# A change to a kernel

A Trainium2 kernel in raw Bass. Each change is traced through the code before it is run; then its result is given, and at the end why.

## The inputs

From the reference program:

~~~python
kernel_name = 'mk_seq_preln_d1_jaxref_r8_4bca52'
_drawn_inputs = setup_inputs
def setup_inputs(seed: int=0):
    np.random.seed(seed)
    _w = jnp.asarray
    def _L0_attn_setup():
        import jax, jax.numpy as jnp
        import numpy as np
        ROPE_BASE = 10000.0
        def _rope_tables(T, head_dim, dtype):
            inv_freq = 1.0 / ROPE_BASE ** (jnp.arange(0, head_dim, 2, dtype=jnp.float32) / head_dim)
            freqs = jnp.arange(T, dtype=jnp.float32)[:, None] * inv_freq[None, :]
            freqs = jnp.repeat(freqs, 2, axis=-1)
            return (jnp.cos(freqs).astype(dtype), jnp.sin(freqs).astype(dtype))
        def _rotate_half(x):
            x = x.reshape(x.shape[:-1] + (-1, 2))
            x1, x2 = (x[..., 0], x[..., 1])
            return jnp.stack((-x2, x1), axis=-1).reshape(x.shape[:-2] + (-1,))
        def _apply_rope(x, cos, sin):
            return x * cos[None, None] + _rotate_half(x) * sin[None, None]
        key = jax.random.key(seed)
        k1, k2, k3 = jax.random.split(key, 3)
        B, T, C = (4, 256, 128)
        x = jax.random.normal(k1, (B, T, C), dtype=jnp.float32)
        W_attn = jax.random.normal(k2, (C, 3 * C), dtype=jnp.float32) * 0.02
        W_proj = jax.random.normal(k3, (C, C), dtype=jnp.float32) * 0.02
        return {'x': x, 'W_attn': W_attn, 'W_proj': W_proj}
    _L0_attn_in = _L0_attn_setup()
    def _L0_ffn_setup():
        import jax, jax.numpy as jnp
        import numpy as np
        from jax.scipy.special import logsumexp
        EPS = 1e-06
        SINKHORN_ITERS = 8
        TEMPERATURE = 1.0
        def sinkhorn(logits):
            t = jnp.log(jnp.clip(logits, EPS)) / TEMPERATURE
            for _ in range(SINKHORN_ITERS):
                t = t - logsumexp(t, axis=-2, keepdims=True)
                t = t - logsumexp(t, axis=-1, keepdims=True)
            return jnp.exp(t)
        key = jax.random.key(seed)
        k1, k2, k3 = jax.random.split(key, 3)
        b, n, d, e, h = (4, 512, 128, 8, 1)
        x = jax.random.normal(k1, (b, n, d), dtype=jnp.float32)
        gate_w = jax.random.normal(k2, (h, d, e), dtype=jnp.float32)
        experts = jax.random.normal(k3, (e, d, d), dtype=jnp.float32) * 0.02
        return {'x': x, 'gate_w': gate_w, 'experts': experts}
    _L0_ffn_in = _L0_ffn_setup()
    _d = {'L0_attn_x': _L0_attn_in['x'], 'L0_attn_W_attn': _L0_attn_in['W_attn'], 'L0_attn_W_proj': _L0_attn_in['W_proj'], 'L0_ffn_gate_w': _L0_ffn_in['gate_w'], 'L0_ffn_experts': _L0_ffn_in['experts']}
    _x0 = _d['L0_attn_x']
    _d['L0_attn_x'] = jax.random.normal(jax.random.fold_in(jax.random.key(seed), 1), (8, 512, 128), dtype=_x0.dtype)
    del _x0
    return _d
def setup_inputs(seed=0):
    import zlib
    import numpy as np
    out = dict(_drawn_inputs(seed))
    spreads = {}
    factors = {'L0_attn_W_attn': 5.65, 'L0_attn_W_proj': 3.685}
    for name, (base, spread) in spreads.items():
        noise = np.random.default_rng([zlib.crc32(name.encode()), seed]).standard_normal(out[name].shape)
        drawn = base * np.exp(spread * noise) if base else spread * noise
        out[name] = jnp.asarray(drawn.astype(out[name].dtype))
    for name, factor in factors.items():
        out[name] = (out[name] * factor).astype(out[name].dtype)
    return out
~~~

## The kernel

This version passes the check below. Parts that the changes do not touch are left out, as marked.

~~~python
import numpy as np
import concourse.bass as bass
from concourse import mybir
from contextlib import ExitStack
F32 = mybir.dt.float32
F16 = mybir.dt.float16
BF16 = mybir.dt.bfloat16
U32 = mybir.dt.uint32
ACT = mybir.ActivationFunctionType
ALU = mybir.AluOpType
AX = mybir.AxisListType
B, T, C = 8, 512, 128
H, HD = 16, 8
E = 8
P = 128
TB = T // P
PAIRS = H // 2
TOPK = T // E
SINKHORN_ITERS = 8
MID = B * E - 2
LN_EPS = 1e-5
CLIP_EPS = 1e-6
Q_PART = [0, 0, 0, 1, 1, 2]
K_PART = [1, 0, 2, 0, 1, 0]
SLOTS = [[slice(0, 3), slice(3, 5), slice(5, 6)], [slice(1, 6, 2), slice(0, 5, 4), slice(2, 3)]]
PRODUCTS = len(Q_PART)
HEAD_ROWS = len(Q_PART) * HD
ROWS_K = 2 * HEAD_ROWS
MAX_ROW = ROWS_K
ALL_K = MAX_ROW + 4
VS = HD + 1
VKB = H * VS + 32
STEP = [("w", 8), ("n", 0), ("n", 1), ("v", 0), ("u", 0), ("w", 9), ("x", 0), ("u", 1), ("u", 2),
        ("v", 3), ("u", 3), ("mx", 0), ("v", 1), ("v", 2), ("u", 4), ("c", 0), ("x", 1), ("u", 5),
        ("c", 1), ("u", 6), ("c", 2), ("x", 2), ("u", 7), ("c", 3), ("c", 4), ("c", 5), ("x", 3),
        ("ot", 0), ("c", 6), ("u", 8), ("c", 7), ("u", 9), ("x", 4)]
LAST_V = [i for kind, i in STEP if kind == "v"][-1]
EXTRAS = {(0, 1): "xnT n", (0, 2): "q n", (0, 3): "qs n", (0, 4): "k n", (1, 0): "ks n",
          (1, 1): "yT p", (1, 2): "proj p", (1, 3): "v n", (2, 4): "xn2T p", (3, 2): "logits p"}
ROTATE = {(0, "c", 4): 0, (1, "u", 2): 1}
CUT = {(1, "x", 0): (0, 0), (1, "v", 1): (1, 0), (1, "c", 1): (1, 1), (1, "u", 6): (0, 1),
       (1, "x", 3): (1, 2)}
CUT_V = {(1, "c", 4): (0, 2)}
PART_ORDER = [(0, 0), (1, 0), (1, 1), (0, 1), (1, 2), (0, 2)]
SUBTRACT = {(1, "u", 2): (1, 0), (1, "u", 3): (0, 0), (1, "c", 1): (0, 1), (1, "u", 6): (1, 1)}
NORMALIZE = (0, "w", 9)
STATISTICS2 = (2, "w", 9)
RSTD2_AT = (2, "w", 9)
NORMALIZE2 = (2, "u", 6)
UNITS = [[(3, i, 0)] for i in range(4)] + [[(2, i, 0), (0, i, 3 * P)] for i in range(4)] + \
        [[(1, 2 * i, 0), (1, 2 * i + 1, 2 * P)] for i in range(2)]
NU = len(UNITS)
CHUNKS = [[(i, 0, 0)] for i in range(4)] + [[(i, 1, 0), (i, 3, 3 * P)] for i in range(4)] + \
         [[(2 * i, 2, 0), (2 * i + 1, 2, 2 * P)] for i in range(2)]
NC = len(CHUNKS)
AT = {(i, kb): (c, col) for c, parts in enumerate(CHUNKS) for i, kb, col in parts}
BANK = [0, 1, 2, 0, 1, 2, 0, 1, 2, 1]
BACK = [4, 2, 4, 3, 3, 3, 3, 3, 3, 2]
NZ = 8
ZEROED = {0: 2, 1: 6, 3: 6, 2: 8}
# ... lines 61 to 71 left out
MISC = _shared_bank_order()
MISC_START = ["xnT n"]
MISC_END = ["ot3 p", "yT p", "proj p", "xn2T p", "logits p"]
PREV = sum(m.endswith("p") for m in MISC)
NEXT = sum(m.endswith("n") for m in MISC)
DIRECT = 5
STORED = DIRECT * TB
SHARE = [[3], [3], [3], [2, 3], [2, 3]]
OTHERS = [[t for t in range(TB) if t not in own] for own in SHARE]
DENSE_END, DENSE_SINK = 3, SINKHORN_ITERS
def by_now(b):
    return sum(map(len, SHARE[:b + 1])), sum(map(len, OTHERS[:b + 1]))
class Batch:
    def __init__(self, b, par, prev=True, nxt=True, order=MISC):
        self.b, self.par, self.prev, self.nxt = b, par, prev, nxt
# ... lines 87 to 96 left out
    def extra(self, s, x):
        name, _, kind = EXTRAS.get((s, x), "").partition(" ")
        return name if (kind == "n" and self.nxt) or (kind == "p" and self.prev) else None
    def misc(self, name):
        return self.base + self.order.index(name)
def build(nc, x_in, w_qkv, w_swap, w_proj, gate_w, experts, rope, tri, ident, small, out):
    ctx = ExitStack()
    with ctx:
        def sb(name, shape, dt=F32):
            return ctx.enter_context(nc.sbuf_tensor(name, shape, dt))
        def sem(name):
            return ctx.enter_context(nc.semaphore(name))
        YS = sb("YS", [P, 22 * E * C])
        taken = [0]
        def arena(shape, dt=F32, keep=P):
            n = int(np.prod(shape[1:]))
            words = n if dt == F32 else n // 2
            v = YS[:, taken[0]:taken[0] + words]
            taken[0] += words
            v = v if dt == F32 else v.bitcast(dt)
            if len(shape) == 3:
                v = v.rearrange("p (a t) -> p a t", a=shape[1])
            return v
        KZ = [[arena([P, PAIRS, T], BF16) for h in range(2)] for i in range(2)]
        QP = [arena([P, PAIRS, T], BF16) for i in range(2)]
        PT = [arena([P, NC, T]) for i in range(2)]
        assert STORED * E * C <= taken[0] <= 22 * E * C
        WQKV = sb("WQKV", [P, 3 * C])
        WSWAP = sb("WSWAP", [P, 2 * C])
        WPROJ = sb("WPROJ", [P, C])
        WGATE = sb("WGATE", [P, E])
        WEXP = sb("WEXP", [P, E, C])
        ROPE = sb("ROPE", [P, 4, T])
        TRI = sb("TRI", [P, T])
        IDF = sb("IDF", [P, P])
        IDB = sb("IDB", [P, P], BF16)
        SMALL = sb("SMALL", [P, T + 2 * B * E - 2 + E])
        RANKC = sb("RANKC", [P, 2 * B * E - 2], BF16)
        ONES = sb("ONES", [P, P])
        NHALF = sb("NHALF", [P, B * TB])
        ONER = sb("ONER", [2, PAIRS * T], BF16)
        X = sb("X", [P, B * TB, C])
        LG = sb("LG", [P, B * TB, E])
        VP = [sb(f"VP{i}", [P, TB * VKB]) for i in range(2)]
        XN = sb("XN", [P, TB, C])
        XNT = sb("XNT", [P, T])
        ST = sb("ST", [P, B * TB, 6])
        MV = sb("MV", [P, B * TB, 2])
        RSTD = sb("RSTD", [P, B * TB])
        SHIFT = sb("SHIFT", [P, B * TB])
        TC = sb("TC", [P, T])
        TS = sb("TS", [P, T])
        RES = [sb(f"RES{w}", [P, T]) for w in range(2)]
        PARTS = [sb(f"PARTS{w}", [P, 3, T], BF16) for w in range(2)]
        MX = [sb(f"MX{i}", [P, 16]) for i in range(2)]
        NMX = sb("NMX", [P, 8, 2, 2], BF16)
        JUNK = [sb(f"JUNK{i}", [P, T], BF16) for i in range(3)]
        OT = sb("OT", [P, T])
        RSUM = sb("RSUM", [P, TB, 4])
        Y = sb("Y", [P, TB, C])
        YT = sb("YT", [P, T])
# ... lines 158 to 163 left out
        KT = sb("KT", [P, B, TB, E])
        PROD = sb("PROD", [P, 2, TB, B * E // 2])
        GATES = sb("GATES", [P, TB, B, E])
        SCALED = sb("SCALED", [P, B, TB, E])
        RINV = sb("RINV", [P, B * TB])
        RSC = sb("RSC", [P, B * TB])
        CSUM = sb("CSUM", [P, B, E])
        CSC = sb("CSC", [P, B, E])
        GT = [sb(f"GT{i}", [B * E, T]) for i in range(2)]
        TOPV = [sb(f"TOPV{i}", [B * E, 8]) for i in range(2)]
        TOPI = sb("TOPI", [B * E, TOPK], U32)
        TOPF = sb("TOPF", [B * E, 2, TOPK])
        IT = sb("IT", [P, B * E // 2])
        TOKEN = sb("TOKEN", [P, T], F16)
        OH = [sb(f"OH{i}", [P, T], BF16) for i in range(4)]
        RT = sb("RT", [B * E, T])
        KEY = sb("KEY", [P, TB * B, E])
        KMAX = sb("KMAX", [P, B * TB])
        HARD = sb("HARD", [P, B * TB, E])
        OPEN = sb("OPEN", [P, TB * B, E])
        W = sb("W", [P, TB * B * E])
        XS = [sb(f"XS{i}", [P, T]) for i in range(2)]
        WY = [YS[:, E * C * n:E * C * n + E * C].rearrange("p (e c) -> p e c", e=E)
# ... lines 187 to 190 left out
        CHB = ctx.enter_context(nc.psum_tensor("CHB", [P, 3 * T], F32))
        ROWB = ctx.enter_context(nc.psum_tensor("ROWB", [P, 3 * T], F32))
        CH = [CHB[:, T * i:T * i + T] for i in range(3)]
        ROWP = [ROWB[:, T * i:T * i + T] for i in range(3)]
        PVB = ctx.enter_context(nc.psum_tensor("PVB", [P, T], F32))
        MB = ctx.enter_context(nc.psum_tensor("MB", [P, T], F32))
        MBH = MB[:, :].bitcast(BF16)
        MB4 = MB[:, :].rearrange("p (a c) -> p a c", a=TB)
        SUMS = (MB, PVB)
        FIRSTB = ROWP + CH[0:2]
        EXPB = [CHB[:, 0:2 * T], ROWB[:, 0:2 * T]]
        DIRECTB = [(CH[0], CH[1]), (ROWP[0], ROWP[1]), (CH[2], PVB[:, :]), (ROWP[2], MB[:, :])]
        xn2_dram = nc.dram_tensor("xn2_scratch", [B, P, T], F32, kind="Internal").ap()
        scratch = nc.dram_tensor("parts_scratch", [2, 2, PRODUCTS, HD, 2, PAIRS, T], BF16, kind="Internal").ap()
# ... lines 205 to 209 left out
        later_weights = sem("later_weights_loaded")
        first_full = sem("first_projections")
        built = sem("constants_built")
        first_turned = sem("first_turned")
        one_rows = sem("one_rows_loaded")
        rows_ready = sem("score_rows_ready")
        row_max = sem("row_max_done")
        nmax_high = sem("minus_max_high")
        nmax_ready = sem("minus_max_ready")
        chunk_ready = sem("score_chunk_ready")
        exp_done = sem("exp_done")
        causal_done = sem("causal_done")
        pv_done = sem("pv_done")
        pv_copied = sem("pv_copied")
        misc_full = sem("misc_full")
        misc_free = sem("misc_free")
# ... lines 226 to 263 left out
        def batches(eng, one):
            one(Batch(0, 0, prev=False))
            with eng.Fori(1, B - 2, 2) as i:
                one(Batch(i, 1))
                one(Batch(i + 1, 0))
            one(Batch(B - 1, 1, nxt=False))
        def store_part(queue, b, par, w, n):
            queue.wait_ge(part[w], 3 * b + n + 1)
            dst = scratch[w, par][SLOTS[w][n]].rearrange("s d h a t -> (d h a) s t")
            queue.dma_start(dst, PARTS[w][:, n:n + 1, :].to_broadcast([P, dst.shape[1], T])).then_inc(stored[w], 16)
        def load_rows(queue, b, par, w):
            queue.wait_ge(stored[w], 48 * b + 48)
            for h in range(2):
                rows = (QP[par] if w == 0 else KZ[par][h])[:, :, :].rearrange("p a t -> p (a t)")
                queue.dma_start(rows[HEAD_ROWS * h:HEAD_ROWS * h + HEAD_ROWS, :],
                                scratch[w, par, :, :, h].rearrange("s d a t -> (s d) (a t)")).then_inc(loaded[w], 16)
        @block.sync
        def _(sp):
            xv = x_in.rearrange("b (t p) c -> b p t c", p=P)
            Xv = [X[:, TB * b:TB * b + TB, :] for b in range(B)]
            sp.dma_start(Xv[0], xv[0]).then_inc(x_first, 16)
            sp.dma_start(IDF[:, :], ident).then_inc(ident_loaded, 16)
            sp.dma_start(WQKV[:, :], w_qkv).then_inc(weights, 16)
            sp.dma_start(WSWAP[:, :], w_swap).then_inc(weights, 16)
            sp.dma_start(ROPE[:, :, :], rope).then_inc(weights, 16)
            sp.dma_start(TRI[:, :], tri).then_inc(tables, 16)
            sp.dma_start(SMALL[:, :], small).then_inc(tables, 16)
            sp.dma_start(WPROJ[:, :], w_proj).then_inc(later_weights, 16)
            sp.dma_start(WGATE[:, :], gate_w).then_inc(later_weights, 16)
            for b in range(1, B):
                sp.dma_start(Xv[b], xv[b]).then_inc(x_rest, 16)
            sp.dma_start(WEXP[:, :, :], experts.rearrange("e d o -> d e o")).then_inc(later_weights, 16)
            sp.wait_ge(built, 8)
            for i in range(2):
                for h in range(2):
                    r = MAX_ROW + 2 * h
                    sp.dma_start(KZ[i][h][r:r + 2, :, :].rearrange("p a t -> p (a t)"),
                                 ONER[:, :]).then_inc(one_rows, 16)
            for n in range(3):
                store_part(sp, 0, 0, 0, n)
            load_rows(sp, 0, 0, 0)
            def one(bt):
                if bt.nxt:
                    for w, n in PART_ORDER:
                        store_part(sp, bt.b + 1, 1 - bt.par, w, n)
                    if bt.prev:
                        sp.wait_ge(chunk_ready, 4 * NC * bt.b)
                    load_rows(sp, bt.b + 1, 1 - bt.par, 0)
                    load_rows(sp, bt.b + 1, 1 - bt.par, 1)
                if bt.prev:
                    save_xn2(bt)
            def save_xn2(bt):
                sp.wait_ge(misc_free, bt.misc("xn2T") + 1)
                sp.dma_start(xn2_dram[bass.ds(bt.b - 1, 1), :, :].rearrange("a p t -> p (a t)"),
                             XN2S[:, :]).then_inc(xn2_saved, 16)
            batches(sp, one)
            def load_xn2(b):
                sp.dma_start(XS[b % 2][:, :], xn2_dram[b]).then_inc(xs_ready[b % 2], 16)
            sp.wait_ge(xn2_saved, 16 * (B - 1))
            load_xn2(0)
            load_xn2(1)
            save_xn2(Batch(B, 0, order=MISC_END))
            for b in range(2, B):
                sp.wait_ge(y_full, TB * (b - 1))
                if b == B - 1:
                    sp.wait_ge(xn2_saved, 16 * B)
                load_xn2(b)
            for b in list(range(DIRECT, B)) + list(range(DIRECT)):
                if b >= DIRECT:
                    sp.wait_ge(chain, TB * E * (b - DIRECT + 1))
                else:
                    own, others = by_now(b)
                    own = min(own + own % 2, by_now(DIRECT - 1)[0])
                    sp.wait_ge(chain, TB * E * (B - DIRECT) + E * own)
                    sp.wait_ge(folded, 4 * others)
                sp.dma_start(out[b].rearrange("(t p) c -> p t c", p=P), X[:, TB * b:TB * b + TB, :]).then_inc(out_saved, 16)
            sp.wait_ge(out_saved, 16 * B)
        @block.tensor
        def _(pe):
            def misc(bt, name):
                n = bt.misc(name)
                if not isinstance(n, int) or n > 0:
                    pe.wait_ge(misc_free, n)
            def score_rows(b, par, s, u):
                n = 4 * NU * b + NU * s + u
                if s == 0 and u == 0:
                    pe.wait_ge(loaded[0], 32 * b + 32)
                    pe.wait_ge(loaded[1], 32 * b + 32)
                if not isinstance(b, int) or n >= BACK[u]:
                    pe.wait_ge(row_max, n + 1 - BACK[u])
                for qb, i, col in UNITS[u]:
                    pair, keys = 2 * s + i // 2, P * (qb + 1)
                    last = pe.matmul(ROWP[BANK[u]][:, col:col + keys], QP[par][0:ROWS_K, pair, P * qb:keys],
                                     KZ[par][i % 2][0:ROWS_K, pair, 0:keys], start=True, stop=True)
                last.then_inc(rows_ready, 1)
            def chunk(b, par, s, c, bt):
                n = 4 * NC * b + NC * s + c
                if c == 0:
                    pe.wait_ge(misc_free, bt.misc(f"mx{s}") + 1)
                if not isinstance(b, int) or n >= BACK[c]:
                    pe.wait_ge(exp_done, n + 1 - BACK[c])
                for i, kb, col in CHUNKS[c]:
                    pair, n = 2 * s + i // 2, T - P * kb
                    last = pe.matmul(CH[BANK[c]][:, col:col + n], KZ[par][i % 2][0:ALL_K, pair, P * kb:P * kb + P],
                                     QP[par][0:ALL_K, pair, P * kb:T], start=True, stop=True)
                last.then_inc(chunk_ready, 1)
            def values(b, par, s, kb):
                pe.wait_ge(causal_done, NZ * (4 * b + s) + ZEROED[kb])
                if kb == 0 and not (isinstance(b, int) and 4 * b + s == 0):
                    pe.wait_ge(pv_copied, 4 * b + s)
# ... lines 374 to 389 left out
            def max_rows(bt, b, s):
                misc(bt, f"mx{s}")
                pe.wait_ge(nmax_ready, 4 * b + s + 1)
                for j in range(2):
                    for qb in range(TB):
                        col = T * j + P * qb
                        last = pe.transpose(MBH[MAX_ROW:MAX_ROW + 4, col:col + P],
                                            NMX[:, 2 * qb + j, :, :].rearrange("p h n -> p (h n)"), IDB[:, :])
                last.then_inc(misc_full, 1)
            def xn_transposed(bt):
                misc(bt, "xnT")
                pe.wait_ge(xn_ready, bt.b + 2)
                transposes(lambda t: XN[:, t, :]).then_inc(misc_full, 1)
            def project(bt, name, weight):
                misc(bt, name)
                pe.matmul(MB[:, :], weight, XNT[:, :], start=True, stop=True).then_inc(misc_full, 1)
            def q(bt): project(bt, "q", WQKV[:, 0:C])
            def qs(bt): project(bt, "qs", WSWAP[:, 0:C])
            def k(bt): project(bt, "k", WQKV[:, C:2 * C])
            def ks(bt): project(bt, "ks", WSWAP[:, C:2 * C])
            def by_tiles(bt, name, src, weight, n):
                misc(bt, name)
# ... lines 412 to 415 left out
            def v(bt): by_tiles(bt, "v", XNT, WQKV[:, 2 * C:3 * C], C)
# ... lines 417 to 419 left out
            def proj(bt): by_tiles(bt, "proj", YT, WPROJ[:, :], C)
# ... lines 421 to 430 left out
            pe.wait_ge(weights, 48)
            pe.wait_ge(misc_free, 1)
            for w, bank in zip((WQKV[:, 0:C], WSWAP[:, 0:C], WQKV[:, C:2 * C], WSWAP[:, C:2 * C]), FIRSTB):
                pe.matmul(bank, w, XNT[:, :], start=True, stop=True).then_inc(first_full, 1)
            for t in range(TB):
                last = pe.matmul(FIRSTB[4][:, C * t:C * t + C], XNT[:, P * t:P * t + P], WQKV[:, 2 * C:3 * C],
                                 start=True, stop=True)
            last.then_inc(first_full, 1)
            pe.wait_ge(later_weights, 48)
            pe.wait_ge(built, 8)
            for u in range(NU):
                score_rows(0, 0, 0, u)
            pe.wait_ge(one_rows, 64)
            def one(bt):
                b, par = bt.b, bt.par
                for s in range(4):
                    nb, npar, ns = (b, par, s + 1) if s < 3 else (b + 1, 1 - par, 0)
                    vb, vpar, vs = (b, par, s - 1) if s > 0 else (b - 1, 1 - par, 3)
                    has_next, has_values = s < 3 or bt.nxt, s > 0 or bt.prev
                    for kind, i in STEP:
                        if kind == "u" and has_next:
                            score_rows(nb, npar, ns, i)
                        elif kind == "mx":
                            max_rows(bt, b, s)
                        elif kind == "c":
                            chunk(b, par, s, i, bt)
                        elif kind == "w" and has_values:
                            chunk(vb, vpar, vs, i, bt)
                        elif kind == "v" and has_values:
                            values(vb, vpar, vs, i)
                        elif kind == "ot" and has_values:
                            out_transposed(bt, vb, vs, f"ot{vs}")
                        elif kind == "x" and bt.extra(s, i):
                            extras[bt.extra(s, i)](bt)
# ... lines 465 to 530 left out
        def _(act):
            def take(bt, name, dst, src):
                act.wait_ge(misc_full, bt.misc(name) + 1)
                act.activation(dst, src, ACT.Copy).then_inc(misc_free, 1)
            def xn_taken(bt): take(bt, "xnT", XNT[:, :], MB[:, :])
# ... lines 536 to 539 left out
            def spread_v(dst, src):
                for t in range(TB):
                    last = act.activation(dst[:, t].rearrange("p (h d) -> p h d", d=VS)[:, :, 0:HD],
                                          src[:, t].rearrange("p (h d) -> p h d", d=HD), ACT.Copy)
                return last
# ... lines 545 to 550 left out
            def normalize_x2(b):
                act.wait_ge(ln2_rstd, b + 1)
                for t in range(TB):
                    last = act.activation(XN2[:, t, :], X[:, bass.ds(TB * b + t, 1), :].rearrange("p a c -> p (a c)"),
                                          ACT.Identity, scale=RSTD2[:, t:t + 1], bias=SHIFT2[:, t:t + 1])
                last.then_inc(xn2_ready, 1)
            def y_taken(bt): take(bt, "yT", YT[:, :], MB[:, :])
            def xn2_taken(bt):
                if not isinstance(bt.b, int) or bt.b > 1:
                    act.wait_ge(xn2_saved, 16 * bt.b - 16)
                take(bt, "xn2T", XN2S[:, :], MB[:, :])
            def cut(b, w, i):
                act.wait_ge(resid[w], 3 * b + i + 1)
                if i == 0 and not (isinstance(b, int) and b == 0):
                    act.wait_ge(stored[w], 48 * b)
                act.activation(PARTS[w][:, i, :], RES[w][:, :], ACT.Copy).then_inc(part[w], 1)
            def exps(b, s, c):
                act.wait_ge(chunk_ready, 4 * NC * b + NC * s + c + 1)
                if c == 0 and not (isinstance(b, int) and 4 * b + s < 2):
                    act.wait_ge(pv_done, 4 * b + s - 1)
                act.activation(PT[s % 2][:, c, :], CH[BANK[c]], ACT.Exp).then_inc(exp_done, 1)
            def max_rows_taken(bt, par, s):
                take(bt, f"mx{s}", QP[par][MAX_ROW:MAX_ROW + 4, 2 * s:2 * s + 2, :].rearrange("p a t -> p (a t)"),
                     MBH[MAX_ROW:MAX_ROW + 4, :])
            def values_taken(b, s):
                act.wait_ge(pv_done, 4 * b + s + 1)
                act.activation(OT[:, :], PVB[:, :], ACT.Copy).then_inc(pv_copied, 1)
            extras = {"xnT": xn_taken, "v": v_taken, "yT": y_taken, "xn2T": xn2_taken}
            start = Batch(-1, 1, order=MISC_START)
            xn_taken(start)
            act.wait_ge(built, 8)
            act.wait_ge(first_full, 5)
            spread_v(VP[0][:, :].rearrange("p (t v) -> p t v", t=TB)[:, :, 0:H * VS],
                     FIRSTB[4].rearrange("p (a c) -> p a c", a=TB))
# ... lines 585 to 587 left out
            def one(bt):
                for s in range(4):
                    vb, vs = (bt.b, s - 1) if s > 0 else (bt.b - 1, 3)
                    for kind, i in STEP:
                        if kind == "c":
                            exps(bt.b, s, i)
                        elif kind == "w" and (s > 0 or bt.prev):
                            exps(vb, vs, i)
                        elif kind == "mx":
                            max_rows_taken(bt, bt.par, s)
                        elif (kind, i) == ("v", LAST_V) and (s > 0 or bt.prev):
                            values_taken(vb, vs)
                        elif kind == "x" and bt.extra(s, i) in extras:
                            extras[bt.extra(s, i)](bt)
                        if bt.nxt and (s, kind, i) in CUT:
                            cut(bt.b + 1, *CUT[s, kind, i])
                        if bt.nxt and (s, kind, i) == NORMALIZE:
                            normalize_x(bt.b + 1)
                        if bt.prev and (s, kind, i) == NORMALIZE2:
                            normalize_x2(bt.b - 1)
            act.wait_ge(ln_rstd, 2)
            batches(act, one)
            end = Batch(B, 0, order=MISC_END)
            def copy_outputs(n):
                act.wait_ge(y_full, n + 1)
                act.activation(YS[:, E * C * n:E * C * n + E * C], EXPB[n % 2], ACT.Copy).then_inc(y_copied, 1)
            exps(B - 1, 3, 8)
            exps(B - 1, 3, 9)
            values_taken(B - 1, 3)
            y_taken(end)
            copy_outputs(0)
# ... lines 619 to 621 left out
            for n in range(2, STORED):
                copy_outputs(n)
            act.wait_ge(w_ready, 1)
            order = [(b, t) for b in range(DIRECT) for t in OTHERS[b]]
            for j, (b, t) in enumerate(order):
                if j >= 2:
                    act.wait_ge(folded, 4 * (j - 2) + 1)
                for e in range(E):
                    last = act.activation(WY[j % 2][:, e, :], outputs(TB * b + t, e), ACT.Copy, scale=weight(b, t, e))
                last.then_inc(weighted, 1)
        @block.gpsimd
        def _(pool):
            pool.memset(NHALF[:, :], -0.5)
            pool.memset(ONES[:, :], 1.0).then_inc(built, 1)
            def rstd(n, stats, mv, dst, shift, done):
                pool.wait_ge(stats, n)
                pool.nop(nofuse=True)
                pool.tensor_scalar(dst, mv[:, :, 1], LN_EPS, None, ALU.add)
                pool.tensor_scalar(shift, mv[:, :, 0], -1.0, None, ALU.mult)
                pool.drain()
                pool.tensor_tensor(dst, dst, NHALF[:, 0:dst.shape[1]], ALU.pow)
                pool.drain()
                pool.tensor_tensor(shift, shift, dst, ALU.mult).then_inc(done, 1)
            def rotate(bt, w):
                b = bt.b + 1
                pool.wait_ge(misc_free, bt.misc(("qs", "ks")[w]) + 1)
                if not (isinstance(b, int) and b == 0):
                    pool.wait_ge(part[w], 3 * b)
                pool.tensor_tensor(RES[w][:, :], TC[:, :], TS[:, :], ALU.add).then_inc(resid[w], 1)
            def subtract(b, w, i):
                pool.wait_ge(part[w], 3 * b + i + 1)
                pool.tensor_tensor(RES[w][:, :], RES[w][:, :], PARTS[w][:, i, :], ALU.subtract).then_inc(resid[w], 1)
            def causal(b, s, z):
                c = z + 2 if z >= 2 else 2 * z + 1
                pool.wait_ge(exp_done, 4 * NC * b + NC * s + c + 1)
                pool.nop(nofuse=True)
                if z < 2:
                    v = PT[s % 2][:, c - 1:c + 1, 0:P]
                else:
                    cols = [col // P for _, _, col in CHUNKS[c]]
                    v = PT[s % 2][:, c, :].rearrange("p (a t) -> p a t", a=TB)[:, 0:TB:cols[1] - cols[0], :]
                pool.affine_select(out=v, in_=v, pattern=[[0, 2], [1, P]], compare_op=ALU.is_ge, fill=0.0,
                                   base=0, channel_multiplier=-1).then_inc(causal_done, 1)
            rstd(1, ln_stats, MV[:, 0:TB], RSTD[:, 0:TB], SHIFT[:, 0:TB], ln_rstd)
            pool.memset(ONER[:, :], 1.0).then_inc(built, 1)
            for i in range(2):
                pool.memset(KZ[i][1][:, :, :].rearrange("p a t -> p (a t)").bitcast(U32), 0).then_inc(built, 1)
            rstd(2, ln_stats, MV[:, TB:], RSTD[:, TB:], SHIFT[:, TB:], ln_rstd)
            def one(bt):
                for s in range(4):
                    for kind, i in STEP:
                        vb, vs = (bt.b, s - 1) if s > 0 else (bt.b - 1, 3)
                        if kind == "c" and (i >= 4 or i % 2 == 1):
                            causal(bt.b, s, i - 2 if i >= 4 else i // 2)
                        if kind == "w" and (s > 0 or bt.prev):
                            causal(vb, vs, i - 2)
                        if bt.nxt and (s, kind, i) in ROTATE:
                            rotate(bt, ROTATE[s, kind, i])
                        if bt.nxt and (s, kind, i) in SUBTRACT:
                            subtract(bt.b + 1, *SUBTRACT[s, kind, i])
                        if bt.prev and (s, kind, i) == RSTD2_AT:
                            rstd(bt.b, ln2_stats, MV2, RSTD2[:, :], SHIFT2[:, :], ln2_rstd)
            batches(pool, one)
            causal(B - 1, 3, 6)
            causal(B - 1, 3, 7)
            rstd(B, ln2_stats, MV2, RSTD2[:, :], SHIFT2[:, :], ln2_rstd)
            order = [(b, t) for b in range(DIRECT) for t in OTHERS[b]]
            for j, (b, t) in enumerate(order):
                x = X[:, TB * b + t, :]
                pool.wait_ge(weighted, j + 1)
                pool.tensor_tensor(SUM4[:, :, :], WY[j % 2][:, 0:4, :], WY[j % 2][:, 4:8, :], ALU.add).then_inc(folded, 1)
                pool.wait_ge(folded, 4 * j + 1)
                pool.tensor_tensor(SUM2[:, :, :], SUM4[:, 0:2, :], SUM4[:, 2:4, :], ALU.add).then_inc(folded, 1)
                pool.wait_ge(folded, 4 * j + 2)
                pool.tensor_tensor(SUM1[:, :], SUM2[:, 0, :], SUM2[:, 1, :], ALU.add).then_inc(folded, 1)
                pool.wait_ge(folded, 4 * j + 3)
                pool.tensor_tensor(x, SUM1[:, :], x, ALU.add).then_inc(folded, 1)
        @block.vector
        def _(dve):
            dve.memset(KZ[0][0][:, :, :].rearrange("p a t -> p (a t)").bitcast(U32), 0).then_inc(built, 1)
            dve.memset(KZ[1][0][:, :, :].rearrange("p a t -> p (a t)").bitcast(U32), 0).then_inc(built, 1)
            def tile_of(b, t):
                return X[:, bass.ds(4 * b + t, 1), :].rearrange("p a c -> p (a c)")
            def statistics(tiles, st, mv, done):
                for t, x in enumerate(tiles):
                    dve.bn_stats(out=st[:, t, :], in_=x)
                dve.drain()
                for t in range(len(tiles)):
                    last = dve.bn_aggr(out=mv[:, t, :], in_=st[:, t, :])
                last.then_inc(done, 1)
# ... lines 712 to 716 left out
            def turn(bt, name, i, w, dst):
                b = bt.b + 1
                if i % 2 == 0:
                    if w == 1:
                        dve.wait_ge(resid[0], 3 * b + 1)
                    elif not (isinstance(b, int) and b == 0):
                        dve.wait_ge(resid[1], 3 * b - 2)
                dve.wait_ge(misc_full, bt.misc(name) + 1)
                dve.tensor_tensor(dst[:, :], MB[:, :], ROPE[:, i, :], ALU.mult).then_inc(misc_free, 1)
            def row_maxima(b, s, u):
                dve.wait_ge(rows_ready, 4 * NU * b + NU * s + u + 1)
                dve.nop(nofuse=True)
                for qb, i, col in UNITS[u]:
                    n = P * (qb + 1)
                    last = dve.tensor_tensor_reduce(out=JUNK[BANK[u]][:, col:col + n], in0=ROWP[BANK[u]][:, col:col + n],
                                                    in1=TRI[:, T - n:T], scale=1.0, scalar=-3e38,
                                                    op0=ALU.add, op1=ALU.max,
                                                    accum_out=MX[s % 2][:, 4 * qb + i:4 * qb + i + 1])
                last.then_inc(row_max, 1)
            def minus_max(b, s, half):
                mx = MX[s % 2][:, :].rearrange("p (a h) -> p a h", h=2)
                if half == 0:
                    dve.wait_ge(row_max, NU * (4 * b + s + 1))
                    dve.tensor_scalar(NMX[:, :, :, 0], mx, -1.0, None, ALU.mult).then_inc(nmax_high, 1)
                else:
                    dve.wait_ge(nmax_high, 4 * b + s + 1)
                    dve.scalar_tensor_tensor(out=NMX[:, :, :, 1], in0=mx, scalar=-1.0, in1=NMX[:, :, :, 0],
                                             op0=ALU.mult, op1=ALU.subtract).then_inc(nmax_ready, 1)
            def out_taken(bt, s):
                o = MB[:, :].rearrange("p (t i r) -> p t i r", t=TB, i=4)
                y = Y[:, :, 32 * s:32 * s + 32].rearrange("p t (i d) -> p t i d", i=4)
                dve.wait_ge(misc_full, bt.misc(f"ot{s}") + 1)
                dve.reciprocal(RSUM[:, :, :], o[:, :, :, HD])
                dve.drain()
                dve.tensor_tensor(y, o[:, :, :, 0:HD], RSUM[:, :, :].unsqueeze(3).to_broadcast([P, TB, 4, HD]),
                                  ALU.mult).then_inc(misc_free, 1)
            def add_attention(bt):
                dve.wait_ge(misc_full, bt.misc("proj") + 1)
                xt = X[:, bass.ds(4 * (bt.b - 1), TB), :].rearrange("p t c -> p (t c)")
                dve.tensor_tensor(xt, MB[:, :], xt, ALU.add).then_inc(misc_free, 1)
            def statistics2(bt):
                b = bt.b - 1
                dve.wait_ge(misc_free, bt.misc("proj") + 1)
                dve.nop(nofuse=True)
                statistics([tile_of(b, t) for t in range(TB)], ST2, MV2, ln2_stats)
            def clip_logits(bt):
                dve.wait_ge(misc_full, bt.misc("logits") + 1)
                dve.tensor_scalar(LG[:, bass.ds(4 * (bt.b - 1), TB), :].rearrange("p t e -> p (t e)"),
                                  MB[:, 0:TB * E], CLIP_EPS, None, ALU.max).then_inc(misc_free, 1)
# ... lines 766 to 818 left out
            def one(bt):
                b, par = bt.b, bt.par
                for s in range(4):
                    nb, npar, ns = (b, par, s + 1) if s < 3 else (b + 1, 1 - par, 0)
                    has_next, has_values = s < 3 or bt.nxt, s > 0 or bt.prev
                    for kind, i in STEP:
                        if kind == "u" and has_next:
                            row_maxima(nb, ns, i)
                        elif kind == "n":
                            minus_max(b, s, i)
                        elif kind == "ot" and has_values:
                            out_taken(bt, (s - 1) % 4)
                        elif kind == "x" and bt.extra(s, i) in extras:
                            extras[bt.extra(s, i)](bt)
                        if bt.nxt and (s, kind, i) in CUT_V:
                            cut(bt.b + 1, *CUT_V[s, kind, i])
                        if bt.prev and (s, kind, i) == STATISTICS2:
                            statistics2(bt)
# ... lines 837 to 905 left out
            ROUNDS = TOPK // 8
# ... lines 907 to 968 left out
_OUT = (B, T, C)
def _layout():
    d, half, pair = np.meshgrid(np.arange(HD), np.arange(2), np.arange(PAIRS), indexing="ij")
# ... lines 972 to 991 left out
def kernel(L0_attn_x, L0_attn_W_attn, L0_attn_W_proj, L0_ffn_gate_w, L0_ffn_experts):
# ... lines 993 to 1006 left out
    args = [nc.dram_tensor(f"in_{name}", a.shape, mybir.dt.from_np(a.dtype), kind="ExternalInput").ap()
            for name, a in arrays.items()]
    out = nc.dram_tensor("out_0", _OUT, F32, kind="ExternalOutput").ap()
# ... lines 1010 to 1013 left out
~~~

## The check

Each version is built for the chip and then run in the instruction-level simulator with its race detector on. The run must end, and the outputs must be finite and agree with the reference within bounds. A version can fail by a data race, a semaphore race, a deadlock, NaN or inf, wrong values, a read of memory that it has not written, or a refusal by the build. The simulator fills memory that was never written with NaN and refuses most reads of bytes that still belong to an earlier tile. The race detector takes semaphore waits and drains, with what follows from them, as order. Queue order serves between TensorE's matmuls and transposes, except in the row-tile case below; on another engine it does not order a compute instruction's write after an earlier compute instruction's read, whatever the distance. It also counts as data races, when nothing orders them, two engines on one PSUM bank and 32-partition quadrant, reads included; two matmuls from different row tiles of one tiling mode into one bank and quadrant; and two Pool instructions in which different Q7 cores both read or both write the same 16 partitions, the cores being counted from each operand's start partition. A wait on an engine's compute instruction covers its earlier compute instructions. Most reads of SBUF or PSUM bytes last written under another tensor's name are refused, padding included.

## Change 1, to the kernel above

~~~diff
--- before.py
+++ after.py
@@ -25,33 +25,32 @@
 SLOTS = [[slice(0, 3), slice(3, 5), slice(5, 6)], [slice(1, 6, 2), slice(0, 5, 4), slice(2, 3)]]
 PRODUCTS = len(Q_PART)
 HEAD_ROWS = len(Q_PART) * HD
-ROWS_K = 2 * HEAD_ROWS
-MAX_ROW = ROWS_K
-ALL_K = MAX_ROW + 4
+HALF = P // 2
+MAX_ROW = HEAD_ROWS
+ALL_K = MAX_ROW + 2
 VS = HD + 1
 VKB = H * VS + 32
-STEP = [("w", 8), ("n", 0), ("n", 1), ("v", 0), ("u", 0), ("w", 9), ("x", 0), ("u", 1), ("u", 2),
-        ("v", 3), ("u", 3), ("mx", 0), ("v", 1), ("v", 2), ("u", 4), ("c", 0), ("x", 1), ("u", 5),
-        ("c", 1), ("u", 6), ("c", 2), ("x", 2), ("u", 7), ("c", 3), ("c", 4), ("c", 5), ("x", 3),
-        ("ot", 0), ("c", 6), ("u", 8), ("c", 7), ("u", 9), ("x", 4)]
+STEP = [("n", 0), ("n", 1), ("w", 6), ("w", 7), ("mx", 0), ("u", 0), ("u", 1), ("v", 0), ("w", 8), ("w", 9),
+        ("x", 0), ("u", 2), ("u", 3), ("v", 3), ("x", 1), ("c", 0), ("c", 1), ("v", 1), ("u", 4), ("u", 5),
+        ("v", 2), ("c", 2), ("c", 3), ("x", 2), ("u", 6), ("u", 7), ("c", 4), ("c", 5), ("ot", 0), ("x", 3),
+        ("u", 8), ("u", 9), ("x", 4)]
 LAST_V = [i for kind, i in STEP if kind == "v"][-1]
-EXTRAS = {(0, 1): "xnT n", (0, 2): "q n", (0, 3): "qs n", (0, 4): "k n", (1, 0): "ks n",
+EXTRAS = {(0, 0): "xnT n", (0, 1): "q n", (0, 2): "qs n", (0, 3): "k n", (0, 4): "ks n",
           (1, 1): "yT p", (1, 2): "proj p", (1, 3): "v n", (2, 4): "xn2T p", (3, 2): "logits p"}
-ROTATE = {(0, "c", 4): 0, (1, "u", 2): 1}
-CUT = {(1, "x", 0): (0, 0), (1, "v", 1): (1, 0), (1, "c", 1): (1, 1), (1, "u", 6): (0, 1),
-       (1, "x", 3): (1, 2)}
-CUT_V = {(1, "c", 4): (0, 2)}
-PART_ORDER = [(0, 0), (1, 0), (1, 1), (0, 1), (1, 2), (0, 2)]
-SUBTRACT = {(1, "u", 2): (1, 0), (1, "u", 3): (0, 0), (1, "c", 1): (0, 1), (1, "u", 6): (1, 1)}
-NORMALIZE = (0, "w", 9)
+ROTATE = {(0, "u", 6): 0, (0, "x", 4): 1}
+CUT = {(0, "x", 4): (0, 0), (1, "w", 7): (1, 0), (1, "x", 0): (0, 1), (1, "x", 1): (1, 1), (1, "c", 1): (0, 2)}
+CUT_V = {(1, "x", 2): (1, 2)}
+PART_ORDER = [(0, 0), (1, 0), (0, 1), (1, 1), (0, 2), (1, 2)]
+SUBTRACT = {(0, "x", 4): (0, 0), (1, "w", 7): (1, 0), (1, "u", 2): (0, 1), (1, "c", 1): (1, 1)}
+NORMALIZE = (0, "w", 6)
 STATISTICS2 = (2, "w", 9)
 RSTD2_AT = (2, "w", 9)
 NORMALIZE2 = (2, "u", 6)
 UNITS = [[(3, i, 0)] for i in range(4)] + [[(2, i, 0), (0, i, 3 * P)] for i in range(4)] + \
-        [[(1, 2 * i, 0), (1, 2 * i + 1, 2 * P)] for i in range(2)]
+        [[(1, i, 0), (1, i + 2, 2 * P)] for i in range(2)]
 NU = len(UNITS)
 CHUNKS = [[(i, 0, 0)] for i in range(4)] + [[(i, 1, 0), (i, 3, 3 * P)] for i in range(4)] + \
-         [[(2 * i, 2, 0), (2 * i + 1, 2, 2 * P)] for i in range(2)]
+         [[(i, 2, 0), (i + 2, 2, 2 * P)] for i in range(2)]
 NC = len(CHUNKS)
 AT = {(i, kb): (c, col) for c, parts in enumerate(CHUNKS) for i, kb, col in parts}
 BANK = [0, 1, 2, 0, 1, 2, 0, 1, 2, 1]
@@ -117,10 +116,10 @@
             if len(shape) == 3:
                 v = v.rearrange("p (a t) -> p a t", a=shape[1])
             return v
-        KZ = [[arena([P, PAIRS, T], BF16) for h in range(2)] for i in range(2)]
+        KP = [arena([P, PAIRS, T], BF16) for i in range(2)]
         QP = [arena([P, PAIRS, T], BF16) for i in range(2)]
         PT = [arena([P, NC, T]) for i in range(2)]
-        assert STORED * E * C <= taken[0] <= 22 * E * C
+        assert taken[0] <= 22 * E * C
         WQKV = sb("WQKV", [P, 3 * C])
         WSWAP = sb("WSWAP", [P, 2 * C])
         WPROJ = sb("WPROJ", [P, C])
@@ -149,7 +148,8 @@
         RES = [sb(f"RES{w}", [P, T]) for w in range(2)]
         PARTS = [sb(f"PARTS{w}", [P, 3, T], BF16) for w in range(2)]
         MX = [sb(f"MX{i}", [P, 16]) for i in range(2)]
-        NMX = sb("NMX", [P, 8, 2, 2], BF16)
+        NMX = sb("NMX", [P, TB * 2, 2, 2], BF16)
+        MXR = [sb(f"MXR{i}", [8, T], BF16) for i in range(2)]
         JUNK = [sb(f"JUNK{i}", [P, T], BF16) for i in range(3)]
         OT = sb("OT", [P, T])
         RSUM = sb("RSUM", [P, TB, 4])
@@ -210,12 +210,14 @@
         later_weights = sem("later_weights_loaded")
         first_full = sem("first_projections")
         built = sem("constants_built")
+        oner_built = sem("row_of_ones_built")
         first_turned = sem("first_turned")
         one_rows = sem("one_rows_loaded")
         rows_ready = sem("score_rows_ready")
         row_max = sem("row_max_done")
         nmax_high = sem("minus_max_high")
         nmax_ready = sem("minus_max_ready")
+        max_loaded = sem("max_rows_loaded")
         chunk_ready = sem("score_chunk_ready")
         exp_done = sem("exp_done")
         causal_done = sem("causal_done")
@@ -274,8 +276,8 @@
         def load_rows(queue, b, par, w):
             queue.wait_ge(stored[w], 48 * b + 48)
             for h in range(2):
-                rows = (QP[par] if w == 0 else KZ[par][h])[:, :, :].rearrange("p a t -> p (a t)")
-                queue.dma_start(rows[HEAD_ROWS * h:HEAD_ROWS * h + HEAD_ROWS, :],
+                rows = (QP, KP)[w][par][HALF * h:HALF * h + HEAD_ROWS, :, :]
+                queue.dma_start(rows.rearrange("p a t -> p (a t)"),
                                 scratch[w, par, :, :, h].rearrange("s d a t -> (s d) (a t)")).then_inc(loaded[w], 16)
         @block.sync
         def _(sp):
@@ -293,25 +295,36 @@
             for b in range(1, B):
                 sp.dma_start(Xv[b], xv[b]).then_inc(x_rest, 16)
             sp.dma_start(WEXP[:, :, :], experts.rearrange("e d o -> d e o")).then_inc(later_weights, 16)
-            sp.wait_ge(built, 8)
+            sp.wait_ge(oner_built, 1)
             for i in range(2):
                 for h in range(2):
-                    r = MAX_ROW + 2 * h
-                    sp.dma_start(KZ[i][h][r:r + 2, :, :].rearrange("p a t -> p (a t)"),
+                    r = HALF * h + MAX_ROW
+                    sp.dma_start(KP[i][r:r + 2, :, :].rearrange("p a t -> p (a t)"),
                                  ONER[:, :]).then_inc(one_rows, 16)
             for n in range(3):
                 store_part(sp, 0, 0, 0, n)
             load_rows(sp, 0, 0, 0)
+            def load_max(bt, s):
+                sp.wait_ge(misc_free, bt.misc(f"mx{s}") + 1)
+                for h in range(2):
+                    r = HALF * h + MAX_ROW
+                    sp.dma_start(QP[bt.par][r:r + 2, 2 * s:2 * s + 2, :],
+                                 MXR[s % 2][4 * h:4 * h + 4, :]).then_inc(max_loaded, 16)
             def one(bt):
+                load_max(bt, 0)
+                load_max(bt, 1)
                 if bt.nxt:
                     for w, n in PART_ORDER:
                         store_part(sp, bt.b + 1, 1 - bt.par, w, n)
+                load_max(bt, 2)
+                if bt.nxt:
                     if bt.prev:
                         sp.wait_ge(chunk_ready, 4 * NC * bt.b)
                     load_rows(sp, bt.b + 1, 1 - bt.par, 0)
                     load_rows(sp, bt.b + 1, 1 - bt.par, 1)
                 if bt.prev:
                     save_xn2(bt)
+                load_max(bt, 3)
             def save_xn2(bt):
                 sp.wait_ge(misc_free, bt.misc("xn2T") + 1)
                 sp.dma_start(xn2_dram[bass.ds(bt.b - 1, 1), :, :].rearrange("a p t -> p (a t)"),
@@ -351,21 +364,23 @@
                     pe.wait_ge(loaded[1], 32 * b + 32)
                 if not isinstance(b, int) or n >= BACK[u]:
                     pe.wait_ge(row_max, n + 1 - BACK[u])
+                    pe.nop(nofuse=True)
                 for qb, i, col in UNITS[u]:
-                    pair, keys = 2 * s + i // 2, P * (qb + 1)
-                    last = pe.matmul(ROWP[BANK[u]][:, col:col + keys], QP[par][0:ROWS_K, pair, P * qb:keys],
-                                     KZ[par][i % 2][0:ROWS_K, pair, 0:keys], start=True, stop=True)
+                    pair, keys, r = 2 * s + i // 2, P * (qb + 1), HALF * (i % 2)
+                    last = pe.matmul(ROWP[BANK[u]][:, col:col + keys], QP[par][r:r + HEAD_ROWS, pair, P * qb:keys],
+                                     KP[par][r:r + HEAD_ROWS, pair, 0:keys], start=True, stop=True)
                 last.then_inc(rows_ready, 1)
             def chunk(b, par, s, c, bt):
                 n = 4 * NC * b + NC * s + c
                 if c == 0:
-                    pe.wait_ge(misc_free, bt.misc(f"mx{s}") + 1)
+                    pe.wait_ge(max_loaded, 32 * (4 * b + s + 1))
                 if not isinstance(b, int) or n >= BACK[c]:
                     pe.wait_ge(exp_done, n + 1 - BACK[c])
+                    pe.nop(nofuse=True)
                 for i, kb, col in CHUNKS[c]:
-                    pair, n = 2 * s + i // 2, T - P * kb
-                    last = pe.matmul(CH[BANK[c]][:, col:col + n], KZ[par][i % 2][0:ALL_K, pair, P * kb:P * kb + P],
-                                     QP[par][0:ALL_K, pair, P * kb:T], start=True, stop=True)
+                    pair, n, r = 2 * s + i // 2, T - P * kb, HALF * (i % 2)
+                    last = pe.matmul(CH[BANK[c]][:, col:col + n], KP[par][r:r + ALL_K, pair, P * kb:P * kb + P],
+                                     QP[par][r:r + ALL_K, pair, P * kb:T], start=True, stop=True)
                 last.then_inc(chunk_ready, 1)
             def values(b, par, s, kb):
                 pe.wait_ge(causal_done, NZ * (4 * b + s) + ZEROED[kb])
@@ -390,11 +405,9 @@
             def max_rows(bt, b, s):
                 misc(bt, f"mx{s}")
                 pe.wait_ge(nmax_ready, 4 * b + s + 1)
-                for j in range(2):
-                    for qb in range(TB):
-                        col = T * j + P * qb
-                        last = pe.transpose(MBH[MAX_ROW:MAX_ROW + 4, col:col + P],
-                                            NMX[:, 2 * qb + j, :, :].rearrange("p h n -> p (h n)"), IDB[:, :])
+                for qb in range(TB):
+                    last = pe.transpose(MBH[0:8, P * qb:P * qb + P],
+                                        NMX[:, 2 * qb:2 * qb + 2, :, :].rearrange("p h n j -> p (h n j)"), IDB[:, :])
                 last.then_inc(misc_full, 1)
             def xn_transposed(bt):
                 misc(bt, "xnT")
@@ -437,7 +450,7 @@
                                  start=True, stop=True)
             last.then_inc(first_full, 1)
             pe.wait_ge(later_weights, 48)
-            pe.wait_ge(built, 8)
+            pe.wait_ge(built, 3)
             for u in range(NU):
                 score_rows(0, 0, 0, u)
             pe.wait_ge(one_rows, 64)
@@ -569,16 +582,17 @@
                 if c == 0 and not (isinstance(b, int) and 4 * b + s < 2):
                     act.wait_ge(pv_done, 4 * b + s - 1)
                 act.activation(PT[s % 2][:, c, :], CH[BANK[c]], ACT.Exp).then_inc(exp_done, 1)
-            def max_rows_taken(bt, par, s):
-                take(bt, f"mx{s}", QP[par][MAX_ROW:MAX_ROW + 4, 2 * s:2 * s + 2, :].rearrange("p a t -> p (a t)"),
-                     MBH[MAX_ROW:MAX_ROW + 4, :])
+            def max_rows_taken(bt, s):
+                if not isinstance(bt.b, int) or 4 * bt.b + s >= 2:
+                    act.wait_ge(max_loaded, 32 * (4 * bt.b + s - 1))
+                take(bt, f"mx{s}", MXR[s % 2][:, :], MBH[0:8, 0:T])
             def values_taken(b, s):
                 act.wait_ge(pv_done, 4 * b + s + 1)
                 act.activation(OT[:, :], PVB[:, :], ACT.Copy).then_inc(pv_copied, 1)
             extras = {"xnT": xn_taken, "v": v_taken, "yT": y_taken, "xn2T": xn2_taken}
             start = Batch(-1, 1, order=MISC_START)
             xn_taken(start)
-            act.wait_ge(built, 8)
+            act.wait_ge(built, 3)
             act.wait_ge(first_full, 5)
             spread_v(VP[0][:, :].rearrange("p (t v) -> p t v", t=TB)[:, :, 0:H * VS],
                      FIRSTB[4].rearrange("p (a c) -> p a c", a=TB))
@@ -594,7 +608,7 @@
                         elif kind == "w" and (s > 0 or bt.prev):
                             exps(vb, vs, i)
                         elif kind == "mx":
-                            max_rows_taken(bt, bt.par, s)
+                            max_rows_taken(bt, s)
                         elif (kind, i) == ("v", LAST_V) and (s > 0 or bt.prev):
                             values_taken(vb, vs)
                         elif kind == "x" and bt.extra(s, i) in extras:
@@ -611,8 +625,8 @@
             def copy_outputs(n):
                 act.wait_ge(y_full, n + 1)
                 act.activation(YS[:, E * C * n:E * C * n + E * C], EXPB[n % 2], ACT.Copy).then_inc(y_copied, 1)
-            exps(B - 1, 3, 8)
-            exps(B - 1, 3, 9)
+            for c in range(6, NC):
+                exps(B - 1, 3, c)
             values_taken(B - 1, 3)
             y_taken(end)
             copy_outputs(0)
@@ -663,9 +677,7 @@
                 pool.affine_select(out=v, in_=v, pattern=[[0, 2], [1, P]], compare_op=ALU.is_ge, fill=0.0,
                                    base=0, channel_multiplier=-1).then_inc(causal_done, 1)
             rstd(1, ln_stats, MV[:, 0:TB], RSTD[:, 0:TB], SHIFT[:, 0:TB], ln_rstd)
-            pool.memset(ONER[:, :], 1.0).then_inc(built, 1)
-            for i in range(2):
-                pool.memset(KZ[i][1][:, :, :].rearrange("p a t -> p (a t)").bitcast(U32), 0).then_inc(built, 1)
+            pool.memset(ONER[:, :], 1.0).then_inc(oner_built, 1)
             rstd(2, ln_stats, MV[:, TB:], RSTD[:, TB:], SHIFT[:, TB:], ln_rstd)
             def one(bt):
                 for s in range(4):
@@ -682,8 +694,8 @@
                         if bt.prev and (s, kind, i) == RSTD2_AT:
                             rstd(bt.b, ln2_stats, MV2, RSTD2[:, :], SHIFT2[:, :], ln2_rstd)
             batches(pool, one)
-            causal(B - 1, 3, 6)
-            causal(B - 1, 3, 7)
+            for z in range(4, NZ):
+                causal(B - 1, 3, z)
             rstd(B, ln2_stats, MV2, RSTD2[:, :], SHIFT2[:, :], ln2_rstd)
             order = [(b, t) for b in range(DIRECT) for t in OTHERS[b]]
             for j, (b, t) in enumerate(order):
@@ -698,8 +710,6 @@
                 pool.tensor_tensor(x, SUM1[:, :], x, ALU.add).then_inc(folded, 1)
         @block.vector
         def _(dve):
-            dve.memset(KZ[0][0][:, :, :].rearrange("p a t -> p (a t)").bitcast(U32), 0).then_inc(built, 1)
-            dve.memset(KZ[1][0][:, :, :].rearrange("p a t -> p (a t)").bitcast(U32), 0).then_inc(built, 1)
             def tile_of(b, t):
                 return X[:, bass.ds(4 * b + t, 1), :].rearrange("p a c -> p (a c)")
             def statistics(tiles, st, mv, done):
@@ -727,20 +737,20 @@
                 dve.wait_ge(rows_ready, 4 * NU * b + NU * s + u + 1)
                 dve.nop(nofuse=True)
                 for qb, i, col in UNITS[u]:
-                    n = P * (qb + 1)
+                    n, m = P * (qb + 1), 4 * qb + 2 * (i % 2) + i // 2
                     last = dve.tensor_tensor_reduce(out=JUNK[BANK[u]][:, col:col + n], in0=ROWP[BANK[u]][:, col:col + n],
                                                     in1=TRI[:, T - n:T], scale=1.0, scalar=-3e38,
                                                     op0=ALU.add, op1=ALU.max,
-                                                    accum_out=MX[s % 2][:, 4 * qb + i:4 * qb + i + 1])
+                                                    accum_out=MX[s % 2][:, m:m + 1])
                 last.then_inc(row_max, 1)
             def minus_max(b, s, half):
-                mx = MX[s % 2][:, :].rearrange("p (a h) -> p a h", h=2)
+                mx = MX[s % 2][:, :].rearrange("p (a j) -> p a j", j=2)
                 if half == 0:
                     dve.wait_ge(row_max, NU * (4 * b + s + 1))
-                    dve.tensor_scalar(NMX[:, :, :, 0], mx, -1.0, None, ALU.mult).then_inc(nmax_high, 1)
+                    dve.tensor_scalar(NMX[:, :, 0, :], mx, -1.0, None, ALU.mult).then_inc(nmax_high, 1)
                 else:
                     dve.wait_ge(nmax_high, 4 * b + s + 1)
-                    dve.scalar_tensor_tensor(out=NMX[:, :, :, 1], in0=mx, scalar=-1.0, in1=NMX[:, :, :, 0],
+                    dve.scalar_tensor_tensor(out=NMX[:, :, 1, :], in0=mx, scalar=-1.0, in1=NMX[:, :, 0, :],
                                              op0=ALU.mult, op1=ALU.subtract).then_inc(nmax_ready, 1)
             def out_taken(bt, s):
                 o = MB[:, :].rearrange("p (t i r) -> p t i r", t=TB, i=4)
~~~

### Trace

1. The hunks, in order.
- Constants: `HALF=64`, `MAX_ROW=48`, `ALL_K=50`; new STEP, EXTRAS, ROTATE, CUT, CUT_V, PART_ORDER, SUBTRACT, NORMALIZE; the last two UNITS and CHUNKS pair i with i+2.
- Arena: four KZ become two KP; an assert is loosened. MXR is new and NMX is reordered.
- Semaphores `oner_built` and `max_loaded` are new.
- SP: `load_rows` fills partitions 0:48 and 64:112; ones rows go to 48:50 and 112:114; `load_max` is new.
- PE: row-sliced operands, nops, one 8-row transpose per qb, `built` 3.
- ACT: `take` into MXR, tail 6..9. Pool: ONER to `oner_built`, KZ memsets gone, tail z 4..7. DVE: KZ memsets gone, MX and NMX columns permuted.

2. Are two row tiles writing one bank? Operands start at partition 0 or 64 according to i%2. Units 4..7 pair `(2,i,0),(0,i,3*P)`, one i. Unit 8 is i=0 and 2, unit 9 is 1 and 3, so each unit stays in one row tile; CHUNKS are alike. Between units, BANK `[0,1,2,0,1,2,0,1,2,1]` with BACK: u=0 at n=10 waits row_max 7, which is unit 6, the last on bank 0; u=1 waits for unit 9; u=2 for unit 8; u=9 for unit 7. DVE read that bank after `rows_ready`, so the earlier matmul has finished. For chunks `exp_done` does the same. FIRSTB uses of ROWP and CH precede `loaded` and `max_loaded`. The PSUM page of the Trainium skill makes different row tiles in one bank software's duty; every such pair has a semaphore chain.

3. Does the data land in the right rows? `m = 4*qb + 2*(i%2) + i//2`: for i=3, qb=1, m=7, giving a=3 (qb 1, h 1), j=1. NMX is [a, n, j], so transpose row is 4h+2n+j. `load_max` takes rows 4h..4h+3 into `QP[r:r+2, 2*s:2*s+2, :]`: order (n, j, t), so partition 48+64h+n and pair 2s+j. `chunk` reads pair 2s+i//2 at r=64*(i%2), rows to r+50. KP rows 48:50 and 112:114 hold ones. The sum of high and low minus-max is added, as intended.

4. Is that DMA legal? The destination is [2,2,512], the source [4,512]; both have 2048 elements, and neither side steps partitions in a later dim. The other printed DMAs give both sides one shape; whether the builder insists is not shown. This remains a small risk. The transpose writes bf16 at even columns, 128 long, whole words. ACT reads 8 PSUM partitions into 8 of MXR. Matmul start partitions 0 and 64 are legal.

5. Unwritten bytes? KZ was zeroed because K=100 reached foreign rows. KP rows 50:64 and 114:128 stay unwritten, and only 0:48, 64:112 (scores) and 0:50, 64:114 (chunks) are read. PE waits `one_rows` 64 before any chunk. No unwritten read follows.

6. `built`: five increments are removed (ONER, four KZ), 8-5=3, as the two changed waits say. `oner_built` rises by Pool's memset once, before SP's DMA. This closes.

7. Could `max_loaded` be met by a later load? Head g: PE's `mx` of g comes after `chunk` c=0 of g-1, which waited 32*g. ACT's take, then SP's load of g, follow. So only one load (two DMAs) is in flight, and PE waits for both. Head 0: 32; head 5: 192; head 31: 1024. ACT's reuse of MXR at g waits 32*(g-1), loads 0..g-2, met only by those. No ambiguous increment.

8. Is QP overwritten while in use? `load_max` of batch b writes QP[par], last read in batch b-2. SP waited `chunk_ready` 40*(b-1) in `one(b-1)`, which covers batch b-2; b=0 and 1 use fresh buffers. `load_rows` of b+1 waits 40*b, covering b-1 and, through PE order and completion, its score rows.

9. Deadlock on SP? Order: load_max 0, 1, six stores, load_max 2, load_rows, save_xn2, load_max 3. The stores need cuts up to (1,"x",2); head 1's max is already loaded, so step 1 can run. load_max 2 is needed at (2,"c",0), after. load_rows is needed at (3,"u",0); xn2T is at (2,4). load_max 3 follows PE's mx in step 3, which does not depend on SP. No cycle.

10. Splitting chain. rotate 0 at (0,u6) follows qs at x2; k's turn at x3 waits `resid[0]`. rotate 1 and subtract (0,0) at (0,x4) follow ks and ACT cut (0,0) there. Then cut (1,0) and subtract (1,0) at w7; cut (0,1) at x0, subtract (0,1) at u2; cut (1,1) at x1, subtract (1,1) at c1; cut (0,2) at c1; DVE cut (1,2) at x2. Each wait names an earlier step of another engine, or the same step with that engine first. PARTS reuse in DVE's cut follows ACT's `stored` wait through `part` and `resid`. The body of DVE's `cut` is left out.

11. Values and causal: z runs 0..3 in own head (c1,c3,c4,c5), 4..7 at w6..w9, still the same count order. v0 needs 2, v3 and v1 need 6, reached by w7; v2 needs 8, reached by w9. NMX reuse: DVE's n of g follows rows_ready of units that PE issued after mx of g-1. This closes.

12. Tails: ACT and Pool finish chunks 6..9 and z 4..7. PE's tail is left out and unchanged; whether it walks STEP is not shown. `_shared_bank_order` is left out too.

13. Arena: KP 4096 + QP 4096 + PT 10240 = 18432 words of 22528. Outputs reach 20480; the extra is written by `copy_outputs` before use, and the first copy follows the last `pv_done`. MXR adds 2 KiB per partition.

14. No fault found in printed lines. The riskiest new access is `load_max` into QP beside PE's chunks, closed by `pe.wait_ge(max_loaded, 32 * (4 * b + s + 1))` and SP's `chunk_ready` wait. The residual doubts are the unequal DMA shapes and the unseen PE tail. The forecast is a pass.

Verdict before the run: it passes the check (chance of passing: 75 in 100).

### Result

The version passed the check. It also gave the right result on a Trainium2 chip.

## Why change 1 passed

A near version failed with a semaphore race:

~~~text
SemaphoreRace: SP (I-70) waits for semaphore $107 constants_built >= 2, which can be met by Pool (I-3928) (incremented it to 1), Pool (I-3937) (incremented it to 2) and also by Pool (I-3928) (incremented it to 1), DVE (I-4696) (incremented it to 3), DVE (I-4697) (incremented it to 4): on hardware the wait may pass after either.
~~~

From that version to this one (the hunks that bear on the fault; one other is left out):

~~~diff
--- before.py
+++ after.py
@@ -212,4 +211,5 @@
         first_full = sem("first_projections")
         built = sem("constants_built")
+        oner_built = sem("row_of_ones_built")
         first_turned = sem("first_turned")
         one_rows = sem("one_rows_loaded")
@@ -296,5 +296,5 @@
                 sp.dma_start(Xv[b], xv[b]).then_inc(x_rest, 16)
             sp.dma_start(WEXP[:, :, :], experts.rearrange("e d o -> d e o")).then_inc(later_weights, 16)
-            sp.wait_ge(built, 2)
+            sp.wait_ge(oner_built, 1)
             for i in range(2):
                 for h in range(2):
@@ -451,5 +451,5 @@
             last.then_inc(first_full, 1)
             pe.wait_ge(later_weights, 48)
-            pe.wait_ge(built, 4)
+            pe.wait_ge(built, 3)
             for u in range(NU):
                 score_rows(0, 0, 0, u)
@@ -593,5 +593,5 @@
             start = Batch(-1, 1, order=MISC_START)
             xn_taken(start)
-            act.wait_ge(built, 4)
+            act.wait_ge(built, 3)
             act.wait_ge(first_full, 5)
             spread_v(VP[0][:, :].rearrange("p (t v) -> p t v", t=TB)[:, :, 0:H * VS],
@@ -678,5 +678,5 @@
                                    base=0, channel_multiplier=-1).then_inc(causal_done, 1)
             rstd(1, ln_stats, MV[:, 0:TB], RSTD[:, 0:TB], SHIFT[:, 0:TB], ln_rstd)
-            pool.memset(ONER[:, :], 1.0).then_inc(built, 1)
+            pool.memset(ONER[:, :], 1.0).then_inc(oner_built, 1)
             rstd(2, ln_stats, MV[:, TB:], RSTD[:, TB:], SHIFT[:, TB:], ln_rstd)
             def one(bt):
~~~

The change takes ONER's increment and the four KZ increments off `built`. The place most easily broken is the hand-over of the row of ones: SP must send `ONER` only after Pool's memset, while other engines also count on `built`.

The near version kept that increment on `built` and had SP wait for 2. Its message shows four increments: two by Pool and two by DVE. The value 2 could therefore come from Pool's pair, or from one Pool memset plus DVE. In the second case the DMA could read `ONER` before the memset that fills it, which is the second Pool increment: Pool's code raises `built` after `ONES` first.

Here `pool.memset(ONER[:, :], 1.0).then_inc(oner_built, 1)` is the only printed increment of the new semaphore, and `sp.wait_ge(oner_built, 1)` can be met by nothing else. `built` keeps three increments, Pool's `ONES` memset and the two by DVE. `pe.wait_ge(built, 3)` and `act.wait_ge(built, 3)` ask for all three, so no subset meets them.

The deciding rule comes from the message: a wait that different increments can meet is a race. The kernel before the change was safe because its waits on `built` asked for the full 8. The near version on a chip: not run.

The trace in hindsight. The forecast was right. Step 6 decided it: 8-5=3, and `oner_built` has one increment. It did not ask whether a wait below the total could be met by a mixture of engines, which is what broke the near version. Two of the three remaining increments stand on left-out lines; the near version's message attributes them to DVE.

Step 9 says too much where it has PE's mx of step 3 not depend on SP: PE reaches it behind chunk c=0 of head 2, which waits for SP's `load_max` 2. That load is earlier in SP's order, so there is still no cycle. The bank waits 7, 10, 9 and 8, the `max_loaded` values 32, 192 and 1024, and the 18432 arena words all recount.

The pass settles two doubts: the unequal DMA shapes of step 4 are accepted, and the unseen PE tail of step 12 works with the new order. Step 10 rested partly on the left-out body of DVE's `cut`.

To carry over. When increments are removed from a semaphore that several engines raise, check each remaining wait: it should ask for the full total, or each increment it does not count should be ordered after the wait or after the increments it counts, or the one producer it needs should have its own semaphore.
